# A change to a kernel

A Trainium2 kernel in raw Bass. Each change is traced through the code before it is run; then its result is given, and at the end why.

## The inputs

From the reference program:

~~~python
kernel_name = 'mk_adaln_ffn_d1_seqx_r8_3f3190'
~~~

The reference program's inputs, by name, type and shape:

~~~text
x: float32 [8, 256, 128]
cond_8: float32 [8, 8]
L0_cond_skill_gate: float32 [8, 128, 512]
L0_cond_skill_up: float32 [8, 128, 512]
L0_cond_skill_down: float32 [8, 512, 128]
L0_cond_shared_gate: float32 [128, 512]
L0_cond_shared_up: float32 [128, 512]
L0_cond_shared_down: float32 [512, 128]
L0_ffn_shared_w1: float32 [256, 128]
L0_ffn_shared_w2: float32 [128, 256]
L0_ffn_expert_w1: float32 [8, 256, 128]
L0_ffn_expert_w2: float32 [8, 128, 256]
L0_ffn_router_w: float32 [8, 128]
L0_ffn_ln_gamma: float32 [128]
L0_ffn_ln_beta: float32 [128]
~~~

## The kernel

This version passes the check below. Parts that the changes do not touch are left out, as marked.

~~~python
from contextlib import ExitStack
import concourse.bass as bass
from concourse import mybir
P = 128
ALU = mybir.AluOpType
ACT = mybir.ActivationFunctionType
F32 = mybir.dt.float32
F16 = mybir.dt.float16
U32 = mybir.dt.uint32
AX = mybir.AxisListType.X
WS = 256.0
LN_EPS = 1e-5
# ... lines 13 to 15 left out
def moe_adaln_ffn(nc, x, cond, g_w, u_w, d_w, sg_w, su_w, sd_w, fs1, fs2, fe1, fe2, router, gamma, beta, out):
    B, S, D = x.shape
    E, _, I = g_w.shape
    NE, F, _ = fe1.shape
    assert (B, S, D, E, I, NE, F) == (8, 256, P, 8, 512, 8, 256)
    T = B * S
    BT = 2 * S
    NB = T // BT
    NT = BT // P
    NJ = S // P
    W = 3 * I
    SH = E
# ... lines 28 to 34 stand in the diff
    PARTS = [(0, NT), (NT, NT), (2 * NT, NT), (3 * NT, NJ), (3 * NT + NJ, NJ)]
    TT = NB * NT
    TOKENS_AT = [(1, 4), (2, 3), (3, 3)]
# ... lines 38 to 44 stand in the diff
    GP = [2, 4]
    GT = [n + NE - 1 for n in GN]
    DN = TT - NJ
    PIECES = [(0, 0, NT), (0, NT, 2 * NT), (1, 2 * NT, 3 * NT), (1, 3 * NT, DN)]
    TILE_UNITS = [(0, 0, 4), (0, 4, 4), (0, 8, 4), (0, 12, 3), (1, 0, 4), (1, 4, 3), (1, 7, 3), (1, 10, 3)]
    assert all(sum(n for g, _, n in TILE_UNITS if g == h) == GT[h] for h in range(NG))
    UNITS = ([("shared", n) for n in range(NB - 1)] + [("tiles", j) for j in range(len(TILE_UNITS))]
             + [("shared", NB - 1)] + [("dense", d) for d in range(NE // 2)])
    TU = [UNITS.index(("tiles", j)) for j in range(len(TILE_UNITS))]
# ... lines 54 to 58 left out
    with ExitStack() as ctx:
# ... lines 60 to 65 left out
        ident = sb("ident", [P, P])
# ... lines 67 to 72 left out
        rank_desc = sb("rank_desc", [P, NT, NE])
        neg_half = sb("neg_half", [P, NT])
        cond_sb = sb("cond_sb", [P, B, E])
# ... lines 76 to 78 left out
        beta_sb = sb("beta_sb", [P, 1])
        top_v = sb("top_v", [P, B, 8])
        top_i = sb("top_i", [P, B * 8], U32)
        top_d = sb("top_d", [P, B])
        top_t = sb("top_t", [P, B])
        mix_w = sb("mix_w", [P, B * K2])
# ... lines 85 to 92 left out
        at = NF * F + NF * F // 2
        hx16 = [region[:, at + r * BT:at + (r + 1) * BT].bitcast(F16).rearrange("p (h t) -> p h t", h=2)
                for r in range(2)]
        at += 2 * BT
        s_sb = [region[:, at + r * BT:at + (r + 1) * BT] for r in range(4)]
        at += 4 * BT
        hx_last = region[:, at:at + BT].bitcast(F16).rearrange("p (h t) -> p h t", h=2)
# ... lines 100 to 122 left out
        c_sb = sb("c_sb", [P, BT])
        stats = sb("stats", [P, NT, 6])
        mean_var = sb("mean_var", [P, NT, 2])
        var_e = sb("var_e", [P, NT])
        neg_mean = sb("neg_mean", [P, NT])
        rstd = sb("rstd", [P, NT])
        shift = sb("shift", [P, NT])
        norm = sb("norm", [P, TT, P])
        h_all = sb("h_all", [P, T])
        lmax = sb("lmax", [P, NT])
        ldif = sb("ldif", [P, TT, NE])
        score = sb("score", [P, NT, NE])
        smax = sb("smax", [P, NT])
        chosen_e = [sb(f"chosen_e{g}", [P, GN[g] + 1, NE], F16) for g in range(NG)]
        dense_e = sb("dense_e", [P, NJ, NE])
        gate = sb("gate", [P, NJ, NE])
# ... lines 139 to 148 left out
        tile_e = [sb(f"tile_e{g}", [P, GT[g]], U32) for g in range(NG)]
# ... lines 150 to 152 left out
        lth = sb("lth", [P, TT, NE])
        lden = sb("lden", [P, TT, NE])
        lex = sb("lex", [P, TT, NE])
        lsum = sb("lsum", [P, TT])
        prob = sb("prob", [P, TT])
        hsT = [sb(f"hsT{r}", [P, BT]) for r in range(2)]
        routed = sb("routed", [P, TT, D])
# ... lines 160 to 163 left out
        ps_out = [bank("ps_out0"), bank("ps_out1")]
        ps_a = bank("ps_a")
        ps_b = bank("ps_b")
        x_bank = [ps_a, ps_b, ps_a, ps_b]
# ... lines 168 to 175 stand in the diff
        cond_in = sem("cond_in")
        small_in = sem("small_in")
        ffn_in = sem("ffn_in")
        const_done = sem("const_done")
# ... lines 180 to 200 left out
        out_taken = sem("out_taken")
# ... lines 202 to 206 left out
        norm_done = sem("norm_done")
        t2_done = sem("t2_done")
        h_done = sem("h_done")
        logits_done = sem("logits_done")
        lmax_done = sem("lmax_done")
        ldif_done = sem("ldif_done")
        score_done = sem("score_done")
        smax_done = sem("smax_done")
        chosen_done = sem("chosen_done")
        rank_done = sem("rank_done")
        sstep = sem("sstep")
        slots_ready = sem("slots_ready")
# ... lines 219 to 233 left out
        w2_done = sem("w2_done")
# ... lines 235 to 244 left out
        gates_done = sem("gates_done")
        y_stored = [sem(f"y_stored{g}") for g in range(NG)]
        gate_tanh = sem("gate_tanh")
        gstep = sem("gstep")
        prob_done = sem("prob_done")
# ... lines 250 to 262 left out
        def spread(ap, n):
            return ap.unsqueeze(2).broadcast_to([P, ap.shape[1], n])
# ... lines 265 to 268 left out
        def part_cols(part):
            first, tiles = PARTS[part]
            return [(first + t, slice((first + t) % NT * P, ((first + t) % NT + 1) * P)) for t in range(tiles)]
        def unit_rows(j):
            _, first, tiles = TILE_UNITS[j]
# ... lines 274 to 279 left out
        def _(sp):
# ... lines 281 to 303 left out
            sp.dma_start(beta_sb[:, :], beta.rearrange("(p a) -> p a", a=1)).then_inc(small_in, 16)
# ... lines 305 to 321 left out
            for f in range(NF):
                sp.wait_ge(tern_done, f + 1)
                for c in range(FC):
                    cols = slice(f * F + c * P, f * F + (c + 1) * P)
                    sp.dma_start(tern1T[:, cols], tern1[:, cols], transpose=True).then_inc(tern_in[f > 0], 16)
# ... lines 327 to 331 left out
            def store_routed(j):
                g, _, n = TILE_UNITS[j]
                sp.wait_ge(y_taken, TU[j] + 1)
# ... lines 335 to 338 left out
            sp.wait_ge(out_taken, 2 * B)
# ... lines 340 to 343 left out
            def store(first, n, ready, count):
                sp.wait_ge(ready, count)
# ... lines 346 to 350 left out
            store(B - 1, 1, y_taken, len(UNITS))
            store(4, 2, out_ready, 3)
            store(B - 2, 1, out_ready, 4)
            sp.wait_ge(out_stored, 16 * 5)
        @block.tensor
        def _(pe):
# ... lines 357 to 372 left out
            def down(Q, e):
                if Q < SHQ:
                    batch, first, final = Q // 2, Q % 2 == 0, Q % 2 == 1
                    if first and batch >= 2:
                        pe.wait_ge(out_taken, batch - 1)
                    if Q == 0:
                        pe.wait_ge(wlo_done, 1)
                else:
                    batch, first, final = (Q - SHQ) // 4, Q % 4 == 0, Q % 4 == 3
                    if first:
                        pe.wait_ge(out_taken, B + batch - 1)
                alo, count = alo_of(Q)
                pe.wait_ge(alo, count)
                dst = ps_out[batch % 2][:, 0:S]
                for m in range(2):
                    col = 2 * I + (2 * (Q % 2) + m) * P
                    hi, lo = (a16[:, Q % 4, part, m * S:(m + 1) * S] for part in range(2))
                    pe.matmul(dst, w16[:, w_cols(e, 0, col)], hi, start=first and m == 0, stop=False)
                    pe.matmul(dst, w16[:, w_cols(e, 0, col)], lo, start=False, stop=False)
                    last = pe.matmul(dst, w16[:, w_cols(e, 1, col)], hi, start=False, stop=final and m == 1)
                last.then_inc(down_done, 1)
            def x_transpose(n):
# ... lines 395 to 397 left out
                for t in range(NT):
                    last = pe.transpose(x_bank[n][:, t * P:(t + 1) * P],
                                        x_tok[:, (n * NT + t) * P:(n * NT + t + 1) * P], ident[:, :])
                last.then_inc(xt_done, 1)
            def to_tokens(part):
# ... lines 403 to 423 stand in the diff
                pe.wait_ge(bank_free, count)
                for f in range(2 * k, min(2 * k + 2, NF)):
                    if f < F2_DVE:
                        pe.wait_ge(wq_dve, f + 1)
                    else:
                        pe.wait_ge(wq_pool, f - F2_DVE + 1)
                    for c in range(FC):
                        last = pe.transpose(bank_[:, (f % 2) * F + c * P:(f % 2) * F + (c + 1) * P],
                                            f2_raw[:, f * F + c * P:f * F + (c + 1) * P], ident[:, :])
                last.then_inc(w2t_done, 1)
            def ranks(g):
                pe.wait_ge(chosen_done, GP[g])
                wide = (GN[g] + 1) * NE
                picks = chosen_e[g][:, :, :].rearrange("p t e -> p (t e)")
                pe.matmul(ps_b[:, 0:wide], earlier[:, :], picks, start=True, stop=False)
                for s in range(1, GN[g] + 1):
                    last = pe.matmul(ps_b[:, s * NE:wide], ones[:, :], picks[:, 0:wide - s * NE], start=False,
                                     stop=s == GN[g])
                last.then_inc(rank_done, 1)
            def chosen(m):
                at = (m // 2) * 8 + m % 2
                return pe.value_load(top_i[0:1, at:at + 1], min_val=0, max_val=E - 1)
            pe.wait_ge(const_done, 1)
            x_transpose(0)
            experts = [SH] * SHQ
            for Q in range(SHQ):
# ... lines 450 to 454 left out
                if Q >= DOWN_LAG:
                    down(Q - DOWN_LAG, SH)
            pe.wait_ge(small_in, 48)
            pe.transpose(ps_b[:, 0:NE], router_sb[:, :], ident[0:NE, 0:NE]).then_inc(rt_ready, 1)
            pe.wait_ge(pick, 2 * B)
            pe.wait_ge(wlo_done, E + 1)
            experts += [chosen(0)] * 2
            for Q in range(SHQ, NQ):
                i, q = divmod(Q - SHQ, 8)
                gate_up(Q, experts[Q])
                if Q % 2 == 1 and Q < NQ - 1:
                    experts += [chosen((Q - SHQ) // 2 + 1)] * 2
                if (i, q) == (1, 2):
                    second_weights(0, ps_b, rt_copied, 1)
                if (i, q) == (2, 2):
                    second_weights(1, ps_b, ldif_done, 1)
                if (i, q) == (2, 4):
# ... lines 472 to 479 stand in the diff
                    part = FEATURES_AT.index((i, q))
                    to_features(part, w2_done, W2_BEFORE[part])
                if (i, q) in LOGITS_AT:
                    logits(LOGITS_AT.index((i, q)))
                down(Q - DOWN_LAG, experts[Q - DOWN_LAG])
            def sorted_T(j):
                n = TILE_UNITS[j][2]
# ... lines 487 to 496 stand in the diff
            tile_experts = {}
# ... lines 498 to 504 stand in the diff
            def first_layer(u):
                kind, at = UNITS[u]
                hx = hx_of(u)
                pe.wait_ge(hx_done, split_no(u) + 1)
# ... lines 509 to 512 left out
                for k in range(2):
                    if u == 0:
                        pe.wait_ge((gelu_done, prod_done)[k], NQ - 1)
# ... lines 516 to 521 left out
                    elif kind == "dense":
                        f = 2 * at + k + 1
# ... lines 524 to 528 left out
                    else:
                        for t in range(2 * k, min(2 * k + 2, TILE_UNITS[at][2])):
                            for c in range(FC):
                                w = tern1T[:, bass.ds(tile_expert(at, t) * F + c * P, P)]
# ... lines 533 to 537 left out
            def second_layer(u):
                kind, at = UNITS[u]
                pe.wait_ge(w2_done, 1 if kind == "shared" else 5)
                if u < 2:
                    pe.wait_ge((gelu_done, prod_done)[u], NQ)
# ... lines 543 to 545 left out
                for t in range(TILE_UNITS[at][2] if kind == "tiles" else NT):
                    for c in range(FC):
# ... lines 548 to 550 left out
                        elif kind == "dense":
                            s = s_sb[(2 * u + t // NJ) % 4][:, c * S + t % NJ * P:c * S + (t % NJ + 1) * P]
                            f = 2 * at + t // NJ + 1
                            w = w2q[:, f * F + c * P:f * F + (c + 1) * P]
                        else:
                            col = (t % 2) * F + c * P
                            s = s_sb[(2 * u + t // 2) % 4][:, col:col + P]
                            w = w2q[:, bass.ds(tile_expert(at, t) * F + c * P, P)]
                        last = pe.matmul(ps_y[u % 2][:, t * P:(t + 1) * P], s, w, start=c == 0, stop=c == FC - 1)
                last.then_inc(y_done, 1)
            first_layer(0)
# ... lines 562 to 587 stand in the diff
                    second_layer(u - 1)
            second_layer(len(UNITS) - 1)
        @block.scalar
        def _(act):
            act.dma_start(raw_cols(SH_SLOT, 0), sg_w).then_inc(shared_in[0], 16)
# ... lines 593 to 596 left out
            def shared_hi(part):
                act.wait_ge(shared_in[part], 16)
                act.activation(w16[:, w_hi(SH, part * I, I)], raw_cols(SH_SLOT, part), ACT.Copy,
                               scale=WS).then_inc(whi_done, 1)
# ... lines 601 to 603 left out
            def expert_hi(e, slot, part, done, loads):
                act.wait_ge(expert_in[done], loads)
                act.activation(w16[:, w_hi(e, part * I, I)], raw_cols(slot, part), ACT.Copy,
                               scale=WS).then_inc(whi_done, 1)
            def gelu(Q):
# ... lines 609 to 611 left out
                act.activation(g_sb[:, Q % 2, :], ps_gate[Q % 2][:, :], ACT.Gelu_apprx_tanh,
                               scale=1.0 / WS).then_inc(gelu_done, 1)
            def act_part_hi(Q):
                act.wait_ge(prod_done, Q + 1)
                if Q >= 4:
                    act.wait_ge(down_done, Q - 3)
                act.activation(a16[:, Q % 4, 0, :], a_sb[:, Q % 2, :], ACT.Copy).then_inc(ahi_done, 1)
# ... lines 619 to 621 left out
            for Q in range(SHQ):
                i, q = divmod(Q, 4)
                first, final = i == 0, i == B // 2 - 1
                gelu(Q)
                if Q >= 1:
                    act_part_hi(Q - 1)
# ... lines 628 to 633 left out
                if Q == 2:
                    act.wait_ge(pick, 2 * B + 1)
                    act.activation(top_t[:, :], top_d[:, :], ACT.Tanh, scale=0.5).then_inc(pick_tanh, 1)
# ... lines 637 to 642 left out
            def abs_sums(f):
                if f >= 1:
                    act.wait_ge(abs_done, f)
                for c in range(FC):
                    act.activation(abs_junk[:, c * P:(c + 1) * P], f1_raw[:, (f * FC + c) * P:(f * FC + c + 1) * P],
                                   ACT.Abs, scale=1.0 / D, accum_out=sums[:, 3 * f + c:3 * f + c + 1])
                act.activation(abs_junk[:, F:2 * F], f2_raw[:, f * F:(f + 1) * F], ACT.Abs, scale=1.0 / F,
                               accum_out=sums[:, 3 * f + FC:3 * f + FC + 1]).then_inc(abs_done, 1)
            def second_weights(k, bank_):
                cols = slice(2 * k * F, min(2 * k + 2, NF) * F)
                act.wait_ge(w2t_done, k + 1)
                act.activation(w2q[:, cols], bank_[:, 0:cols.stop - cols.start], ACT.Copy).then_inc(w2_done, 1)
# ... lines 655 to 668 stand in the diff
            act.wait_ge(rt_ready, 1)
            act.activation(routerT[:, :], ps_b[:, 0:NE], ACT.Copy).then_inc(rt_copied, 1)
            abs_sums(0)
            for Q in range(SHQ, NQ):
                i, q = divmod(Q - SHQ, 8)
                gelu(Q)
                act_part_hi(Q - 1)
# ... lines 676 to 680 left out
                    abs_sums(7 + q // 2)
                if (i, q) == (1, 2):
                    second_weights(0, ps_b)
                if (i, q) == (2, 2):
# ... lines 685 to 692 stand in the diff
                    features(FEATURES_AT.index((i, q)))
            def sorted_features(j):
                n = TILE_UNITS[j][2] * P
                act.wait_ge(ht_done, j + 1)
                if j >= 2:
                    act.wait_ge(hx_done, split_no(TU[j - 2]) + 1)
                act.activation(hsT[j % 2][:, 0:n], ps_hT[j % 2][:, 0:n], ACT.Identity, bias=beta_sb[:, :],
                               scale=gamma_sb[:, :]).then_inc(ht_taken, 1)
            def silu(u):
                kind, at = UNITS[u]
                if u >= 2:
                    act.wait_ge(y_done, u - 1)
                if kind == "tiles":
                    g, first, n = TILE_UNITS[at]
                    act.wait_ge(tile_scales, g + 1)
                for k in range(2):
                    dst = s_sb[(2 * u + k) % 4]
                    act.wait_ge(z_done, 2 * u + k + 1)
                    if kind == "shared":
                        last = act.activation(dst[:, :], ps_z[k][:, :], ACT.Silu, scale=scales[:, k:k + 1])
                    elif kind == "dense":
                        for c in range(FC):
                            f = 2 * at + k + 1
                            last = act.activation(dst[:, c * S:(c + 1) * S], ps_z[k][:, c * S:(c + 1) * S], ACT.Silu,
                                                  scale=scales[:, 3 * f + c:3 * f + c + 1])
                    else:
                        for t in range(2 * k, min(2 * k + 2, n)):
                            for c in range(FC):
                                col = (t % 2) * F + c * P
# ... lines 722 to 743 stand in the diff
        def _(dve):
            def weight_lo(e, slot, part):
                return dve.scalar_tensor_tensor(out=w16[:, w_lo(e, part * I, I)], in0=raw_cols(slot, part),
                                                scalar=WS, in1=w16[:, w_hi(e, part * I, I)],
                                                op0=ALU.mult, op1=ALU.subtract)
# ... lines 749 to 759 left out
            for b in range(B):
# ... lines 761 to 764 left out
            def product(Q, weight):
                dve.wait_ge(gelu_done, Q + 1)
                dve.wait_ge(gu_done, Q + 1)
                if Q >= 2:
                    alo, count = alo_of(Q - 2)
                    dve.wait_ge(alo, count)
                dve.scalar_tensor_tensor(out=a_sb[:, Q % 2, :], in0=g_sb[:, Q % 2, :], scalar=weight,
                                         in1=ps_up[Q % 2][:, :], op0=ALU.mult, op1=ALU.mult).then_inc(prod_done, 1)
# ... lines 773 to 777 left out
            def take_shared(b):
                dve.wait_ge(down_done, 2 * b + 2)
                dve.tensor_scalar(shared[:, b * S:(b + 1) * S], ps_out[b % 2][:, 0:S], 1.0 / (WS * WS), None,
                                  ALU.mult).then_inc(out_taken, 1)
            for Q in range(SHQ):
                i, q = divmod(Q, 4)
                first, final = i == 0, i == B // 2 - 1
# ... lines 785 to 798 left out
                if Q == 3:
                    dve.wait_ge(pick_tanh, 1)
                    for choice, sign in enumerate((-0.5, 0.5)):
                        last = dve.tensor_scalar(mix[:, :, choice], top_t[:, :], sign, 0.5, ALU.mult, ALU.add)
# ... lines 803 to 807 left out
                if q % 2 == 1:
                    if not first:
# ... lines 810 to 813 left out
            def take_batch(b):
# ... lines 815 to 818 left out
                dve.scalar_tensor_tensor(out=c_sb[:, (b % 2) * S:(b % 2 + 1) * S], in0=ps_out[b % 2][:, 0:S],
                                         scalar=1.0 / (WS * WS), in1=shared[:, b * S:(b + 1) * S],
                                         op0=ALU.mult, op1=ALU.add).then_inc(out_taken, 1)
            def statistics(part):
                first, tiles = PARTS[part]
# ... lines 824 to 830 stand in the diff
                    last = dve.bn_aggr(mean_var[:, t % NT, :], stats[:, t % NT, :])
                last.then_inc(stats_done, 1)
                dve.wait_ge(stats_done, 2 * part + 2)
                if part >= 1:
                    dve.wait_ge(rstd_done, min(part, 3))
                dve.tensor_scalar(var_e[:, cols], mean_var[:, cols, 1], LN_EPS, None, ALU.add)
                dve.tensor_scalar(neg_mean[:, cols], mean_var[:, cols, 0], -1.0, None, ALU.mult).then_inc(var_done, 1)
# ... lines 838 to 844 stand in the diff
                else:
                    g = int(first >= G0[1])
                    picks = chosen_e[g][:, first - G0[g]:first - G0[g] + n, :]
                dve.wait_ge(logits_done, part + 1)
                dve.tensor_reduce(lmax[:, 0:n], lg, AX, ALU.max).then_inc(lmax_done, 1)
                dve.wait_ge(lmax_done, part + 1)
                dve.tensor_tensor(mine, lg, spread(lmax[:, 0:n], NE), ALU.subtract).then_inc(ldif_done, 1)
                dve.wait_ge(ldif_done, part + 1)
                dve.scalar_tensor_tensor(out=score[:, 0:n, :], in0=mine, scalar=0.0, in1=rank_desc[:, 0:n, :],
                                         op0=ALU.is_ge, op1=ALU.mult).then_inc(score_done, 1)
                dve.wait_ge(score_done, part + 1)
                dve.tensor_reduce(smax[:, 0:n], score[:, 0:n, :], AX, ALU.max).then_inc(smax_done, 1)
                dve.wait_ge(smax_done, part + 1)
                dve.tensor_tensor(picks, score[:, 0:n, :], spread(smax[:, 0:n], NE),
                                  ALU.is_equal).then_inc(chosen_done, 1)
            SS = 10
            def sort(g):
                n = GN[g]
                picks = chosen_e[g][:, 0:n, :]
                rank = ps_b[:, 0:n * NE].rearrange("p (t e) -> p t e", e=NE)
                count = ps_b[:, n * NE:(n + 1) * NE]
                dve.wait_ge(sort_const, 1)
                dve.wait_ge(rank_done, g + 1)
                dve.tensor_tensor(over[:, :, 0:n], spread(count, n), tile_start[:, :, 0:n],
                                  ALU.is_gt).then_inc(sstep, 1)
                dve.wait_ge(sstep, SS * g + 1)
                dve.tensor_reduce(n_tiles[:, :], over[:, :, 0:n], AX, ALU.add).then_inc(sstep, 1)
                dve.wait_ge(sstep, SS * g + 2)
                dve.tensor_tensor(n_below[:, :, :], over_rows(n_tiles[:, :], NE), below_e[:, :, :],
                                  ALU.mult).then_inc(sstep, 1)
                dve.wait_ge(sstep, SS * g + 3)
                dve.tensor_reduce(first_tile[:, :], n_below[:, :, :], AX, ALU.add).then_inc(sstep, 1)
                dve.wait_ge(sstep, SS * g + 4)
                dve.tensor_tensor(end_tile[:, :], first_tile[:, :], n_tiles[:, :], ALU.add)
                dve.scalar_tensor_tensor(out=place[:, 0:n, :], in0=over_rows(first_tile[:, :], n), scalar=float(P),
                                         in1=rank, op0=ALU.mult, op1=ALU.add).then_inc(sstep, 1)
                dve.wait_ge(sstep, SS * g + 5)
                dve.tensor_tensor(place[:, 0:n, :], place[:, 0:n, :], picks, ALU.mult).then_inc(sstep, 1)
                dve.wait_ge(sstep, SS * g + 6)
                dve.tensor_reduce(slot_f[:, 0:n], place[:, 0:n, :], AX, ALU.add).then_inc(sstep, 1)
                dve.wait_ge(sstep, SS * g + 7)
                dve.tensor_scalar(slot_u[g][:, :], slot_f[:, 0:n], 0.0, None, ALU.add).then_inc(slots_ready, 1)
            def tile_tables(g):
                tiles = GT[g]
                dve.tensor_tensor(past[:, 0:tiles, 1:NE + 1], tile_no[:, 0:tiles, :], over_rows(end_tile[:, :], tiles),
                                  ALU.is_ge).then_inc(sstep, 1)
                dve.wait_ge(sstep, SS * g + 8)
                dve.tensor_reduce(tile_f[:, 0:tiles], past[:, 0:tiles, 1:NE + 1], AX, ALU.add)
                dve.tensor_tensor(tile_is[:, 0:tiles, :], past[:, 0:tiles, 0:NE], past[:, 0:tiles, 1:NE + 1],
                                  ALU.subtract).then_inc(sstep, 1)
                dve.wait_ge(sstep, SS * g + 9)
                dve.tensor_scalar(tile_e[g][:, :], tile_f[:, 0:tiles], float(NE - 1), 1.0, ALU.min,
                                  ALU.add).then_inc(tiles_ready, 1)
                of_expert = scales[:, 3:3 * NF].rearrange("p (e k) -> p e k", k=3)
                dve.wait_ge(thr_done, NF)
                for c in range(FC):
                    last = dve.tensor_tensor(tile_sc[:, c, 0:tiles, :], tile_is[:, 0:tiles, :],
                                             over_rows(of_expert[:, :, c], tiles), ALU.mult)
                last.then_inc(sstep, 1)
                dve.wait_ge(sstep, SS * g + 10)
                for c in range(FC):
                    last = dve.tensor_reduce(tile_scale[g][:, c, :], tile_sc[:, c, 0:tiles, :], AX, ALU.add)
                last.then_inc(tile_scales, 1)
            def split(u):
                kind, at = UNITS[u]
                dst, no = hx_of(u), split_no(u)
                if kind == "shared":
                    n, src = BT, h_all[:, at * BT:(at + 1) * BT]
                    dve.wait_ge(h_done, len(PARTS) if u == LAST_SHARED else at + 1)
                else:
                    n = TILE_UNITS[at][2] * P
                    src = hsT[at % 2][:, 0:n]
                    dve.wait_ge(ht_taken, at + 1)
                if u in RING and RING.index(u) >= 2:
                    dve.wait_ge(z_done, 2 * RING[RING.index(u) - 2] + 2)
                dve.tensor_copy(dst[:, 0, 0:n], src).then_inc(hx_hi, 1)
                dve.wait_ge(hx_hi, no + 1)
                dve.tensor_tensor(dst[:, 1, 0:n], src, dst[:, 0, 0:n], ALU.subtract).then_inc(hx_done, 1)
            def add_shared(u):
# ... lines 924 to 926 left out
                dve.tensor_tensor(mine, ps_y[u % 2][:, :], mine, ALU.add).then_inc(y_taken, 1)
# ... lines 928 to 933 left out
            def add_dense(u):
                d = UNITS[u][1]
                dve.wait_ge(gates_done, 1)
                dve.wait_ge(y_done, u + 1)
                dve.wait_ge(y_taken, u)
                for k in range(2):
                    for t in range(NJ):
                        mine = x_tok[:, (DN + t) * P:(DN + t + 1) * P]
                        y = ps_y[u % 2][:, (k * NJ + t) * P:(k * NJ + t + 1) * P]
                        last = dve.scalar_tensor_tensor(out=mine, in0=y, scalar=gate[:, t, 2 * d + k:2 * d + k + 1],
                                                        in1=mine, op0=ALU.mult, op1=ALU.add)
# ... lines 945 to 948 left out
            def round_second(f):
                two = slice(3 * f + FC, 3 * f + 3)
                f2 = f2_raw[:, f * F:(f + 1) * F]
                dve.wait_ge(thr_done, f + 1)
                for sign, (dst, op) in enumerate(((above2, ALU.is_gt), (below2, ALU.is_lt))):
                    last = dve.tensor_scalar(dst[:, :], f2, halves[:, sign, two], scales[:, two], op, ALU.mult)
                last.then_inc(second_dve, 1)
# ... lines 956 to 962 stand in the diff
                b = (Q - SHQ) // 4
                product(Q, mix_w[:, 2 * b + q // 2 % 2:2 * b + q // 2 % 2 + 1])
                if Q > SHQ:
                    act_part_lo(Q - 1)
                if Q in (SHQ + 1, SHQ + 3):
                    take_shared(B - 2 + (Q - SHQ) // 2)
                if i >= 1 and q == 2:
                    take_batch(2 * i - 1)
                if (i, q) in TOKENS_AT:
                    statistics(TOKENS_AT.index((i, q)))
                if (i, q) in LOGITS_AT:
                    choose(LOGITS_AT.index((i, q)))
                if (i, q) == (2, 2):
# ... lines 976 to 985 stand in the diff
                    round_second(seconds.index((i, q)))
            def take(u):
                kind, _ = UNITS[u]
                if kind == "tiles":
                    take_routed(u)
                elif kind == "shared":
                    add_shared(u)
# ... lines 993 to 1026 stand in the diff
                for t in range(first, last_tile):
                    mine = x_tok[:, t * P:(t + 1) * P]
                    last = dve.scalar_tensor_tensor(out=mine, in0=routed[:, t, :], scalar=prob[:, t:t + 1], in1=mine,
                                                    op0=ALU.mult, op1=ALU.add)
                last.then_inc(out_ready, 1)
            for u in range(NB - 1, len(UNITS)):
# ... lines 1033 to 1038 stand in the diff
                    finish(1)
            finish(2)
            finish(3)
        @block.gpsimd
        def _(pool):
            pool.memset(ident[:, :], 0.0).then_inc(const_step, 1)
            pool.wait_ge(const_step, 1)
            pool.affine_select(out=ident[:, :], in_=ident[:, :], compare_op=ALU.not_equal, fill=1.0, base=0,
# ... lines 1047 to 1067 left out
            pool.tensor_scalar(w16[:, w_hi(0, 0, W)], region[:, SLOTS[0] * W:(SLOTS[0] + 1) * W], WS, None,
                               ALU.mult).then_inc(e0_hi, 1)
# ... lines 1070 to 1075 left out
            def round_first(f):
# ... lines 1077 to 1080 left out
                for sign in range(2):
                    last = pool.tensor_scalar(halves[:, sign, all3], scales[:, all3], 0.5 - sign, None, ALU.mult)
                last.then_inc(thr_done, 1)
                pool.wait_ge(thr_done, f + 1)
                for sign, (dst, op) in enumerate(((above1, ALU.is_gt), (below1, ALU.is_lt))):
                    for c in range(FC):
                        cols = slice(f * F + c * P, f * F + (c + 1) * P)
                        last = pool.tensor_scalar(dst[:, c * P:(c + 1) * P], f1_raw[:, cols],
# ... lines 1089 to 1094 left out
            def round_second(f):
                two = slice(3 * f + FC, 3 * f + 3)
                f2 = f2_raw[:, f * F:(f + 1) * F]
                for sign, (dst, op) in enumerate(((above2p, ALU.is_gt), (below2p, ALU.is_lt))):
                    last = pool.tensor_scalar(dst[:, :], f2, halves[:, sign, two], scales[:, two], op, ALU.mult)
                last.then_inc(second_pool, 1)
                pool.wait_ge(second_pool, f - F2_DVE + 1)
                pool.tensor_tensor(f2, above2p[:, :], below2p[:, :], ALU.subtract).then_inc(wq_pool, 1)
                pool.wait_ge(wq_pool, f - F2_DVE + 1)
            def deviation(part):
                first, tiles = PARTS[part]
                cols = slice(first % NT, first % NT + tiles)
                pool.wait_ge(var_done, part + 1)
                if part >= 1:
                    pool.wait_ge(norm_done, min(part, 3))
                pool.tensor_tensor(rstd[:, cols], var_e[:, cols], neg_half[:, cols], ALU.pow).then_inc(pow_done, 1)
                pool.wait_ge(pow_done, part + 1)
                pool.tensor_tensor(shift[:, cols], neg_mean[:, cols], rstd[:, cols], ALU.mult).then_inc(rstd_done, 1)
            def scatter(g, t):
                pool.indirect_dma_start(out=sorted_dram[g],
                                        out_offset=bass.IndirectOffsetOnAxis(ap=slot_u[g][:, t:t + 1], axis=0),
                                        in_=norm[:, G0[g] + t, :], in_offset=None).then_inc(scattered[g], 16)
            def gather(k):
                g, first, last_tile = PIECES[k]
                pool.wait_ge(y_stored[g], 16 * len(group_units(g)))
                for t in range(first, last_tile):
                    at = t - G0[g]
                    pool.indirect_dma_start(out=routed[:, t, :], out_offset=None, in_=routed_dram[g],
                                            in_offset=bass.IndirectOffsetOnAxis(ap=slot_u[g][:, at:at + 1], axis=0)
                                            ).then_inc(gathered[k], 16)
            for f in range(NF):
                round_first(f)
                if f == 5:
                    deviation(0)
                if f == 7:
                    deviation(1)
            for f in range(F2_DVE, NF):
                round_second(f)
            pool.wait_ge(cleared, 16 * NG)
            pool.wait_ge(slots_ready, 1)
# ... lines 1135 to 1148 stand in the diff
        "L0_cond_shared_up", "L0_cond_shared_down", "L0_ffn_shared_w1", "L0_ffn_shared_w2", "L0_ffn_expert_w1",
        "L0_ffn_expert_w2", "L0_ffn_router_w", "L0_ffn_ln_gamma", "L0_ffn_ln_beta"]
def kernel(**inputs):
    import numpy as np
    import concourse.bacc as bacc
# ... lines 1154 to 1164 left out
~~~

## The check

Each version is built for the chip and then run in the instruction-level simulator with its race detector on. The run must end, and the outputs must be finite and agree with the reference within bounds. A version can fail by a data race, a semaphore race, a deadlock, NaN or inf, wrong values, a read of memory that it has not written, or a refusal by the build. The simulator fills memory that was never written with NaN and refuses most reads of bytes that still belong to an earlier tile.

## Change 1, to the kernel above

~~~diff
--- before.py
+++ after.py
@@ -28,7 +28,7 @@
     NF = NE + 1
     FC = F // P
     K2 = 2
-    F2_DVE = 7
+    F2_DVE = 8
     DOWN_LAG = 3
     SHQ = 2 * B
     NQ = SHQ + 4 * B
@@ -38,7 +38,7 @@
     NORM_AT = [(1, 6), (2, 5), (3, 5)]
     FEATURES_AT = [(1, 7), (2, 6), (3, 6)]
     LOGITS_AT = [(2, 0), (2, 7), (3, 7)]
-    W2_BEFORE = [1, 3, 4]
+    W2_BEFORE = [1, 3, 5]
     NG = 2
     G0 = [0, 2 * NT]
     GN = [2 * NT, NT + NJ]
@@ -168,8 +168,6 @@
         ps_z = [ps_gate[0], ps_up[0]]
         ps_y = [ps_gate[1], ps_up[1]]
         ps_hT = ps_out
-        t1_bank = [ps_a, ps_a, ps_a, ps_a, ps_out[0]]
-        t2_bank = [ps_b, ps_b, ps_b, ps_b, ps_a]
         x_in = [sem(f"x_in{n}") for n in range(NB)]
         shared_in = [sem(f"shared_in{n}") for n in range(3)]
         expert_in = [sem("expert_in_even"), sem("expert_in_odd")]
@@ -403,21 +401,21 @@
                 first, tiles = PARTS[part]
                 pe.wait_ge(out_taken, B + (first + tiles) // NJ)
                 if part >= 1:
-                    pe.wait_ge(norm_done, min(part, 3))
+                    pe.wait_ge(norm_done, part)
                 for _, cols in part_cols(part):
-                    last = pe.transpose(t1_bank[part][:, cols], c_sb[:, cols], ident[:, :])
+                    last = pe.transpose(ps_a[:, cols], c_sb[:, cols], ident[:, :])
                 last.then_inc(t1_done, 1)
             def to_features(part, bank_free, count):
                 pe.wait_ge(norm_done, part + 1)
                 pe.wait_ge(bank_free, count)
                 for t, cols in part_cols(part):
-                    last = pe.transpose(t2_bank[part][:, cols], norm[:, t, :], ident[:, :])
+                    last = pe.transpose(ps_b[:, cols], norm[:, t, :], ident[:, :])
                 last.then_inc(t2_done, 1)
             def logits(part):
                 at = PARTS[part][0] % NT * P
                 pe.wait_ge(h_done, part + 1)
                 for i, (t, _) in enumerate(part_cols(part)):
-                    last = pe.matmul(t2_bank[part][:, at + i * NE:at + (i + 1) * NE], h_all[:, t * P:(t + 1) * P],
+                    last = pe.matmul(ps_b[:, at + i * NE:at + (i + 1) * NE], h_all[:, t * P:(t + 1) * P],
                                      routerT[:, :], start=True, stop=True)
                 last.then_inc(logits_done, 1)
             def second_weights(k, bank_, bank_free, count):
@@ -472,8 +470,10 @@
                     second_weights(2, ps_b, w2_done, 2)
                 if (i, q) == (3, 0):
                     ranks(0)
-                if (i, q) == (3, 5):
+                if (i, q) == (3, 2):
                     second_weights(3, ps_b, slots_ready, 1)
+                if (i, q) == (3, 4):
+                    second_weights(4, ps_b, w2_done, 4)
                 if (i, q) in TOKENS_AT:
                     to_tokens(TOKENS_AT.index((i, q)))
                 if (i, q) in FEATURES_AT:
@@ -487,10 +487,8 @@
                 pe.wait_ge(hs_in[j], 16)
                 if j >= 2:
                     pe.wait_ge(ht_taken, j - 1)
-                elif j == 1:
-                    pe.wait_ge(w2_done, 5)
                 else:
-                    pe.wait_ge(norm_done, len(PARTS))
+                    pe.wait_ge(out_taken, 2 * B - 1 + j)
                 for t in range(n):
                     last = pe.transpose(ps_hT[j % 2][:, t * P:(t + 1) * P], hs_sb[j][:, t, :], ident[:, :])
                 last.then_inc(ht_done, 1)
@@ -498,7 +496,8 @@
             def experts_of(g):
                 pe.wait_ge(tiles_ready, g + 1)
                 _, tile_experts[g] = nc.values_load_multi_w_load_instructions(
-                    tile_e[g][0:1, :], engines=[mybir.EngineType.PE], min_val=1, max_val=NE, bass_reorder=False)
+                    tile_e[g][0:1, :], engines=[mybir.EngineType.PE], min_val=1, max_val=NE, bass_reorder=False,
+                    skip_runtime_bounds_check_because="tile_tables takes the minimum of a count and NE - 1, and adds 1")
             def tile_expert(j, t):
                 g, first, _ = TILE_UNITS[j]
                 return tile_experts[g][first + t]
@@ -562,26 +561,28 @@
             down(NQ - 3, experts[NQ - 3])
             to_tokens(3)
             down(NQ - 2, experts[NQ - 2])
-            experts_of(0)
-            down(NQ - 1, experts[NQ - 1])
             first_layer(1)
             second_layer(0)
+            down(NQ - 1, experts[NQ - 1])
             to_features(3, ldif_done, 3)
-            to_tokens(4)
-            second_weights(4, ps_hT[1], out_taken, 2 * B)
             first_layer(2)
             logits(3)
             second_layer(1)
-            to_features(4, norm_done, 4)
             ranks(1)
             sorted_T(0)
+            experts_of(0)
             second_layer(2)
-            logits(4)
             sorted_T(1)
             for u in range(NB - 1, len(UNITS)):
                 first_layer(u)
+                if u == TU[0]:
+                    to_tokens(4)
                 if u == TU[2]:
                     experts_of(1)
+                if u == TU[3]:
+                    to_features(4, slots_ready, 2)
+                if u == TU[4]:
+                    logits(4)
                 if u in TU and u + 2 in TU:
                     sorted_T(TU.index(u + 2))
                 if u > TU[0]:
@@ -655,14 +656,14 @@
             def normalise(part):
                 act.wait_ge(rstd_done, part + 1)
                 for t, cols in part_cols(part):
-                    last = act.activation(norm[:, t, :], t1_bank[part][:, cols], ACT.Identity,
+                    last = act.activation(norm[:, t, :], ps_a[:, cols], ACT.Identity,
                                           bias=shift[:, t % NT:t % NT + 1], scale=rstd[:, t % NT:t % NT + 1])
                 last.then_inc(norm_done, 1)
             def features(part):
                 first, tiles = PARTS[part]
                 act.wait_ge(t2_done, part + 1)
                 act.activation(h_all[:, first * P:(first + tiles) * P],
-                               t2_bank[part][:, first % NT * P:(first % NT + tiles) * P], ACT.Identity, bias=beta_sb[:, :],
+                               ps_b[:, first % NT * P:(first % NT + tiles) * P], ACT.Identity, bias=beta_sb[:, :],
                                scale=gamma_sb[:, :]).then_inc(h_done, 1)
             act.wait_ge(small_in, 48)
             act.wait_ge(ffn_in, 64)
@@ -685,8 +686,10 @@
                     second_weights(1, ps_b)
                 if (i, q) == (2, 4):
                     second_weights(2, ps_b)
-                if (i, q) == (3, 5):
+                if (i, q) == (3, 2):
                     second_weights(3, ps_b)
+                if (i, q) == (3, 4):
+                    second_weights(4, ps_b)
                 if (i, q) in NORM_AT:
                     normalise(NORM_AT.index((i, q)))
                 if (i, q) in FEATURES_AT:
@@ -722,22 +725,24 @@
                                 last = act.activation(dst[:, col:col + P], ps_z[k][:, col:col + P], ACT.Silu,
                                                       scale=tile_scale[g][:, c, first + t:first + t + 1])
                     last.then_inc(silu_done, 1)
-            act_part_hi(NQ - 1)
             act.wait_ge(thr_done, NF)
             silu(0)
+            act_part_hi(NQ - 1)
             normalise(3)
+            features(3)
             silu(1)
-            features(3)
-            normalise(4)
-            second_weights(4, ps_hT[1])
             silu(2)
-            features(4)
             sorted_features(0)
             sorted_features(1)
-            act.wait_ge(ldif_done, len(PARTS))
-            act.activation(lth[:, :, :], ldif[:, :, :], ACT.Tanh, scale=0.5).then_inc(gate_tanh, 1)
             for u in range(NB - 1, len(UNITS)):
                 silu(u)
+                if u == TU[2]:
+                    normalise(4)
+                if u == TU[3]:
+                    features(4)
+                if u == TU[5]:
+                    act.wait_ge(ldif_done, len(PARTS))
+                    act.activation(lth[:, :, :], ldif[:, :, :], ACT.Tanh, scale=0.5).then_inc(gate_tanh, 1)
                 if u in TU and u + 2 in TU:
                     sorted_features(TU.index(u + 2))
         @block.vector
@@ -824,7 +829,7 @@
                 cols = slice(first % NT, first % NT + tiles)
                 dve.wait_ge(t1_done, part + 1)
                 for t, at in part_cols(part):
-                    last = dve.bn_stats(stats[:, t % NT, :], t1_bank[part][:, at])
+                    last = dve.bn_stats(stats[:, t % NT, :], ps_a[:, at])
                 last.then_inc(stats_done, 1)
                 dve.wait_ge(stats_done, 2 * part + 1)
                 for t, _ in part_cols(part):
@@ -838,7 +843,7 @@
             def choose(part):
                 first, n = PARTS[part]
                 at = first % NT * P
-                lg = t2_bank[part][:, at:at + n * NE].rearrange("p (t e) -> p t e", e=NE)
+                lg = ps_b[:, at:at + n * NE].rearrange("p (t e) -> p t e", e=NE)
                 mine = ldif[:, first:first + n, :]
                 if first >= DN:
                     picks = dense_e[:, :, :]
@@ -956,7 +961,7 @@
                 dve.wait_ge(second_dve, f + 1)
                 dve.tensor_tensor(f2, above2[:, :], below2[:, :], ALU.subtract).then_inc(wq_dve, 1)
                 dve.wait_ge(wq_dve, f + 1)
-            seconds = [(0, 3), (0, 5), (0, 7), (1, 1), (1, 3), (1, 6), (2, 1)]
+            seconds = [(0, 3), (0, 5), (0, 7), (1, 1), (1, 3), (1, 6), (2, 1), (2, 5)]
             dve.wait_ge(pick, 2 * B + 2)
             for Q in range(SHQ, NQ):
                 i, q = divmod(Q - SHQ, 8)
@@ -976,10 +981,6 @@
                     split(0)
                 if (i, q) == (3, 0):
                     sort(0)
-                if (i, q) == (3, 1):
-                    split(1)
-                if (i, q) == (3, 4):
-                    tile_tables(0)
                 if q == 6:
                     take_batch(2 * i)
                 if (i, q) in seconds:
@@ -993,34 +994,36 @@
                 else:
                     add_dense(u)
             statistics(3)
+            split(1)
+            choose(2)
             act_part_lo(NQ - 1)
             take_batch(B - 1)
             split(2)
-            statistics(4)
             choose(3)
+            tile_tables(0)
             take(0)
             sort(1)
+            split(TU[0])
             take(1)
-            split(TU[0])
-            choose(4)
             split(TU[1])
             take(2)
-            tile_tables(1)
-            dve.wait_ge(gate_tanh, 1)
-            dve.tensor_scalar(lden[:, :, :], lth[:, :, :], -1.0, 1.0, ALU.mult, ALU.add).then_inc(gstep, 1)
-            dve.wait_ge(gstep, 1)
-            dve.reciprocal(lden[:, :, :], lden[:, :, :]).then_inc(gstep, 1)
-            dve.wait_ge(gstep, 2)
-            dve.scalar_tensor_tensor(out=lex[:, :, :], in0=lth[:, :, :], scalar=1.0, in1=lden[:, :, :],
-                                     op0=ALU.add, op1=ALU.mult).then_inc(gstep, 1)
-            dve.wait_ge(gstep, 3)
-            dve.tensor_reduce(lsum[:, :], lex[:, :, :], AX, ALU.add).then_inc(gstep, 1)
-            dve.wait_ge(gstep, 4)
-            dve.reciprocal(prob[:, :], lsum[:, :]).then_inc(prob_done, 1)
-            dve.wait_ge(prob_done, 1)
-            dve.wait_ge(chosen_done, len(PARTS))
-            dve.tensor_tensor(gate[:, :, :], dense_e[:, :, :], spread(prob[:, DN:TT], NE),
-                              ALU.mult).then_inc(gates_done, 1)
+            statistics(4)
+            def routing():
+                dve.wait_ge(gate_tanh, 1)
+                dve.tensor_scalar(lden[:, :, :], lth[:, :, :], -1.0, 1.0, ALU.mult, ALU.add).then_inc(gstep, 1)
+                dve.wait_ge(gstep, 1)
+                dve.reciprocal(lden[:, :, :], lden[:, :, :]).then_inc(gstep, 1)
+                dve.wait_ge(gstep, 2)
+                dve.scalar_tensor_tensor(out=lex[:, :, :], in0=lth[:, :, :], scalar=1.0, in1=lden[:, :, :],
+                                         op0=ALU.add, op1=ALU.mult).then_inc(gstep, 1)
+                dve.wait_ge(gstep, 3)
+                dve.tensor_reduce(lsum[:, :], lex[:, :, :], AX, ALU.add).then_inc(gstep, 1)
+                dve.wait_ge(gstep, 4)
+                dve.reciprocal(prob[:, :], lsum[:, :]).then_inc(prob_done, 1)
+                dve.wait_ge(prob_done, 1)
+                dve.wait_ge(chosen_done, len(PARTS))
+                dve.tensor_tensor(gate[:, :, :], dense_e[:, :, :], spread(prob[:, DN:TT], NE),
+                                  ALU.mult).then_inc(gates_done, 1)
             def finish(k):
                 _, first, last_tile = PIECES[k]
                 dve.wait_ge(gathered[k], 16 * (last_tile - first))
@@ -1033,6 +1036,12 @@
                 kind, at = UNITS[u]
                 if u + 2 in SPLITS:
                     split(u + 2)
+                if u == TU[0]:
+                    tile_tables(1)
+                if u == TU[4]:
+                    choose(4)
+                if u == TU[6]:
+                    routing()
                 take(u)
                 if kind == "dense" and at == 0:
                     finish(0)
@@ -1135,14 +1144,14 @@
             pool.wait_ge(norm_done, GP[0])
             for t in range(GN[0]):
                 scatter(0, t)
-                if t == 1:
+                if t == 2:
                     deviation(2)
             deviation(3)
-            deviation(4)
             pool.wait_ge(slots_ready, 2)
             pool.wait_ge(norm_done, GP[1])
             for t in range(GN[1]):
                 scatter(1, t)
+            deviation(4)
             for k in range(len(PIECES)):
                 gather(k)
 _INS = ["x", "cond_8", "L0_cond_skill_gate", "L0_cond_skill_up", "L0_cond_skill_down", "L0_cond_shared_gate",
~~~

### Trace

1. The diff, in order.
 - `F2_DVE` 7→8, `W2_BEFORE` to [1, 3, 5]: `wq_dve`, `wq_pool`, `w2_done`.
 - `t1_bank`, `t2_bank` removed: parts 0 to 4 now use `ps_a` (tokens) and `ps_b` (features, logits).
 - `to_tokens` waits `norm_done >= part`.
 - PE: `second_weights(3)` to (3, 2), `second_weights(4)` to (3, 4), both in `ps_b`.
 - `sorted_T` waits `out_taken` 15 + j; `experts_of` skips a bounds check.
 - PE tail reordered: `down(NQ-1)` after `second_layer(0)`; part 4 goes into the unit loop.
 - ACT: matching moves of `second_weights`, `normalise(4)`, `features(4)`, the Tanh.
 - DVE: `seconds` gains (2, 5); `split(1)` and `tile_tables(0)` leave the loop; the tail gains `split(1)`, `choose(2)`, `tile_tables(0)`; `statistics(4)`, `choose(4)`, `tile_tables(1)`, `routing` move.
 - Pool: `deviation(2)` after t == 2, `deviation(4)` after the second scatters.

2. Constants: NT = 4, NJ = 2, NB = 4, NF = 9, SHQ = 16, NQ = 48, DN = 14. PARTS are (0,4), (4,4), (8,4), (12,2), (14,2). G0 = [0, 8], GN = [8, 6], GP = [2, 4], GT = [15, 13]. UNITS: u 0–2 shared, 3–10 tiles, 11 shared, 12–15 dense.

3. Second-weight rounding. Does each feature group have a producer? `seconds` now has eight entries, so DVE rounds f = 0..7, the last at (2, 5). `range(F2_DVE, NF)` leaves Pool f = 8, so `wq_pool` reaches 1. `second_weights(3)` waits `wq_dve` up to 8; `second_weights(4)` waits `wq_pool` for `f - F2_DVE + 1` = 1. The counts agree.

4. `ps_b` through the loop. Does any user overwrite an earlier one? `ranks(0)` at (3, 0) waits `chosen_done` 2, after `choose(1)`. `second_weights(3)` at (3, 2) waits `slots_ready` 1; `sort(0)` reads `rank` and `count` several semaphore steps before that increment. `second_weights(4)` at (3, 4) waits `w2_done` 4, ACT's copy of group 3 at (3, 2). `to_features(2, w2_done, 5)` at (3, 6) waits for group 4's copy. Each hand-over has a wait that its reader raises.

5. Can the loop deadlock? `to_tokens(2)` at (3, 3) waits `out_taken` 8 + 12 // 2 = 14 and `norm_done` 2. Eight shared batches plus `take_batch` 0..5, the last at (3, 2), make 14. `normalise(2)` at (3, 5) needs `rstd_done` 3 from `deviation(2)`, issued after three scatters that need only `norm_done` 2, `slots_ready` 1 and `cleared`. `features(2)` follows at (3, 6), `logits(2)` at (3, 7). No cycle appears.

6. How often does DVE run each `choose`? The loop keeps `if (i, q) in LOGITS_AT:` / `choose(LOGITS_AT.index((i, q)))`, and `LOGITS_AT` is still `[(2, 0), (2, 7), (3, 7)]`. DVE runs Q from 16 to 47. Q = 32 gives (2, 0): `choose(0)`. Q = 39 gives (2, 7): `choose(1)`. Q = 47 gives (3, 7): `choose(2)`. The tail then runs `statistics(3)`, `split(1)`, and the added `choose(2)`. So part 2 is chosen twice. PE has no second counterpart: `logits(2)` occurs once, at (3, 7), followed by `logits(3)` and `logits(4)`.

7. Is the second `choose(2)` harmless because it recomputes the same values? Semaphores before it: `lmax_done`, `ldif_done`, `score_done`, `smax_done`, `chosen_done` are all 3. Its first wait, `logits_done >= 3`, has been met already. Then:
 - `dve.tensor_reduce(lmax[:, 0:n], lg, AX, ALU.max).then_inc(lmax_done, 1)` writes `lmax` again and will raise the count to 4.
 - `dve.wait_ge(lmax_done, part + 1)` asks for 3, which the first call already gave.
 - `dve.tensor_tensor(mine, lg, spread(lmax[:, 0:n], NE), ALU.subtract)` reads `lmax`.
 Nothing waits for the new reduce. The Trainium skill's VectorE page says the drain does not make a same-engine read-after-write safe, and that a semaphore removes the stale read. The two accesses to `lmax` are therefore unordered. The same holds for `ldif` into `score`, `score` into `smax`, and `smax` into `picks`, as each wait asks for 3.

8. Does a later wait restore order? The repeat leaves the five counters one ahead. In `choose(3)`, part = 3: the reduce increments `lmax_done` from 4 to 5, while the wait asks for 4, already met by the repeat. So `choose(3)` has the same unprotected chain. `choose(4)` likewise asks for 5 against a count heading to 6.

9. Effect across engines. `ranks(1)` waits `chosen_done` GP[1] = 4, which the second `choose(2)` supplies in place of `choose(3)`. PE issues `ranks(1)` after `logits(3)` and `second_layer(1)`; it reads `chosen_e1[:, 0:7, :]`, whose entries 4 and 5 `choose(3)` writes only after `logits_done` 4. No semaphore then orders that write before PE's read. `ranks(1)` also overwrites `ps_b[:, 0:56]` while `choose(3)` may still read its logits from `ps_b[:, 0:16]`: same bank, different engines.

10. Does `to_features(3, ldif_done, 3)` also collide with the repeated read of `ps_b`? It comes after `down(NQ-1)`, which waits on `alo_of(47)`; the definition of that is left out. If it names the `act_part_lo(47)` increment, DVE issues that after the repeat. This point stays undecided and is not needed.

11. Remaining places. `sorted_T(0)` and `(1)` write `ps_out[0]` and `ps_out[1]` after `out_taken` 15 and 16, the takes of batches 6 and 7, so the banks are free. `to_tokens(4)` waits `out_taken` 16 and `norm_done` 4. `to_features(4, slots_ready, 2)` follows `sort(1)`'s last read of `ps_b`. `deviation(4)` comes after scatters that need `norm_done` 4 only. These places show no cycle. Extra increments can only release waits early, so the duplicate brings no hang of its own.

12. Weighing. The duplicate call meets stale counts on every schedule. Its first effect is an unordered write and read of `lmax` on VectorE, then the same in `choose(3)`, then PE against VectorE on `chosen_e1` and `ps_b`. A semaphore report is conceivable, since a repeated increment meets `chosen_done` 4, but all those increments come from one queue in order. Wrong values would appear only later. The forecast is that the race detector stops on a data race.

Verdict before the run: it fails with a data race (chance of passing: 4 in 100).

### Result

The version failed with a data race.

~~~text
RaceCondition: Single-core race (core 0)
READ(lmax) without proper synchronization with prior op WRITE(lmax) which is DVE instruction #233, but this READ is only synchronized with DVE instructions through #231.
Prior Instruction I-6115 : DVE TensorReduce wait:S[logits_done]>=3 out=[dt.float32@lmax_set:[[4, 128], [1, 4]]] in=[dt.float32@ps_b_set:[[512, 128], [8, 4], [1, 8]]] op=AluOpType.max axis=AxisListType.X  update:S[lmax_done]++1
Current Instruction I-6117 : DVE TensorTensor wait:S[lmax_done]>=3 out=[dt.float32@ldif_set+64:[[128, 128], [1, 32]]] in=[dt.float32@ps_b_set:[[512, 128], [1, 32]], dt.float32@lmax_set:[[4, 128], [1, 4], [0, 8]]] op=AluOpType.subtract  update:S[ldif_done]++1
~~~

## Trying a fix

Steps 6 and 7 found this fault: I-6115 is the reduce of the repeated `choose(2)`, and I-6117 waits `lmax_done` 3, already reached, so it is synchronized only through #231, short of #233. Part 2 must be chosen once; trimming the loop's list keeps the tail placement that the change added.

~~~diff
--- before.py
+++ after.py
@@ -976,5 +976,5 @@
                 if (i, q) in TOKENS_AT:
                     statistics(TOKENS_AT.index((i, q)))
-                if (i, q) in LOGITS_AT:
+                if (i, q) in LOGITS_AT[:2]:
                     choose(LOGITS_AT.index((i, q)))
                 if (i, q) == (2, 2):
~~~

The loop now chooses parts 0 and 1 and the tail parts 2, 3 and 4, so each wait for `part + 1` counts its own increment and `ranks(1)` again waits for `choose(3)`. PE issues `logits(2)` and `to_tokens(3)` before it needs the tail's `split(1)` or `ldif_done` 3, so no cycle appears. The remaining risk is a second fault in the reordered unit loop or in left-out lines. Chance of passing: 79 in 100.

The patched version passed the check.

The run confirms that one call per part passes the check; the patched version was not run on a chip. The patch cures the fault: the loop stops at part 1, so part 2 is chosen once. It gives up no printed part of the change and adds no wait. Deleting the tail's `choose(2)` would be the other place to mend, but would take back that added line; it was not run.

## Why change 1 failed

The deciding rule: on VectorE, program order does not make a same-engine read-after-write safe, as the Trainium skill's VectorE page says; a wait or an explicit drain has to order it.

The same lines stand in the passing kernel. There each part ran once, so `part + 1` counted exactly that call's increment.

On a chip (not run) the reported pair is likely benign while part 2's logits still stand, since the repeat writes the same maxima. The stale counts carry on, though: `choose(3)` may subtract part 2's maxima, and `ranks(1)` may read picks that `choose(3)` has not written. Harm is likely there.

The trace in hindsight. Steps 6 and 7 decided the case and hold.

One false statement stands in step 11: "scatters that need `norm_done` 4 only". Those scatters also follow `pool.wait_ge(slots_ready, 2)`. `sort(1)` raises it before `statistics(4)`, so no cycle follows.

Step 10 rested on the left-out `alo_of`, said so, and the result does not settle it. The run stopped before step 9's races on `chosen_e1` and `ps_b`, so it did not test them. The patched version lacks them: with one call per part, the fourth `chosen_done` comes from `choose(3)`, after its reads of `ps_b`.

To carry over. When a call is moved out of a loop that is driven by a list of positions, check that the list no longer triggers it. A repeated call whose waits use absolute counts (`part + 1`) finds them already met, and leaves every later call one count short of protection.
